# A change to a kernel

A Trainium2 kernel in raw Bass for eight cores. Each change is traced through the code before it is run; then its result is given, and at the end why.

## The inputs

From the reference program:

~~~python
kernel_name = 'mk_adaln_d2_jaxref_r8_e6a54d'
~~~

The reference program's inputs, by name, type and shape, before any split over the cores:

~~~text
L0_attn_x: float32 [8, 512, 128]
L0_attn_W_qkv: float32 [128, 384]
L0_attn_b_qkv: float32 [384]
L0_attn_W_out: float32 [128, 128]
L0_attn_b_out: float32 [128]
L0_ffn_gate_w: float32 [8, 128]
L0_ffn_rms_w: float32 [128]
L0_ffn_W1: float32 [8, 352, 128]
L0_ffn_W2: float32 [8, 352, 128]
L0_ffn_W3: float32 [8, 128, 352]
L0_c: float32 [8, 128]
L0_wmod: float32 [128, 768]
L1_attn_Wq: float32 [128, 128]
L1_attn_bq: float32 [128]
L1_attn_Wk: float32 [128, 128]
L1_attn_bk: float32 [128]
L1_attn_Wv: float32 [128, 1024]
L1_attn_bv: float32 [1024]
L1_attn_gamma: float32 [128]
L1_attn_beta: float32 [128]
L1_ffn_w_gate: float32 [352, 128]
L1_ffn_w_up: float32 [352, 128]
L1_ffn_w_down: float32 [128, 352]
L1_c: float32 [8, 128]
L1_wmod: float32 [128, 768]
~~~

## The kernel

This version passes the check below. Parts that the changes do not touch are left out, as marked.

~~~python
import math
from contextlib import ExitStack
import concourse.bass as bass
from concourse import mybir
F32 = mybir.dt.float32
F32R = mybir.dt.float32r
BF16 = mybir.dt.bfloat16
U32 = mybir.dt.uint32
ALU = mybir.AluOpType
ACT = mybir.ActivationFunctionType
AX = mybir.AxisListType
CORES = 8
P = 128
S, D = 512, 128
TB = S // P
E, DE = 8, 352
EH = E // 2
# ... lines 18 to 24 left out
HALVES = (range(0, TB // 2), range(TB // 2, TB))
BANK = 512
S_BANKS, T_BANKS = 3, 2
RING = S_BANKS + T_BANKS
class Attention:
    def __init__(self, name, heads, causal):
        self.name, self.heads, self.causal = name, heads, causal
        self.dk = D // heads
        self.rows = 2 + 3 * self.dk + (2 if causal else 0)
        self.block = 28 if causal else 64
        self.per = 4 if causal else 2
        assert self.rows <= self.block
        self.used = self.per * self.block
# ... lines 38 to 44 stand in the diff
        self.units = [[(0, 0)], [(1, 0)], [(2, 0), (3, 256)]] if causal else [[(k, 0)] for k in range(TB)]
        starts = [sum(self.width(v) for v in range(u)) for u in range(len(self.units))]
        self.starts, self.columns = starts, starts[-1] + self.width(len(self.units) - 1)
        self.place = {k: (u, starts[u] + c) for u, unit in enumerate(self.units) for k, c in unit}
    def keys(self, q):
        return P * (q + 1) if self.causal else S
    def first_query(self, k):
        return P * k if self.causal else 0
# ... lines 53 to 55 left out
    def tasks(self, early, between):
        order, behind, credit = list(early), [], 0.0
        given, cost = 1.2, {"T": 1.0, "PV": 0.5 if self.causal else 0.8, "OT": 1.0}
# ... lines 59 to 65 left out
        last = len(self.score_tiles) - 1
        for s in range(self.tiles):
            for n, tile in enumerate(self.score_tiles):
                order.append(("S", s, *tile))
# ... lines 70 to 81 left out
                        [("M", self.tiles - 1)] + self.merge(behind, self.second(self.tiles - 1)))
    def causal_tail(self, behind):
        s, g, last = self.tiles - 1, self.groups - 1, len(self.units) - 1
        turned = lambda u: [("T", s * self.per + i, u) for i in range(self.per)]
        before = [task for task in behind if task[0] == "T"]
# ... lines 87 to 113 left out
    def blocks(self, *half):
# ... lines 115 to 117 left out
        self.banks, self.count, self.ready, self.read, self.kinds = banks, len(read), ready, read, kinds
# ... lines 119 to 121 left out
class Slot:
    def __init__(self, slots, layer, *task):
        self.slots, self.n = next((s, s.number[layer, task]) for s in slots if task[0] in s.kinds)
        which = self.n % self.slots.count
        self.bank, self.read = self.slots.banks[:, which, :], self.slots.read[which]
    def wait_free(self, pe):
        wait(pe, self.read, self.n // self.slots.count)
    def made(self, instruction):
        instruction.then_inc(self.slots.ready, 1)
    def wait_ready(self, engine):
        engine.wait_ge(self.slots.ready, self.n + 1)
    def wait_read(self, engine):
        engine.wait_ge(self.read, self.n // self.slots.count + 1)
def columns(half):
    return slice(S // 2 * half, S // 2 * (half + 1))
def wait(engine, semaphore, value):
    if value > 0:
        engine.wait_ge(semaphore, value)
def wait_all(engine, waits):
    for semaphore, value in waits:
        engine.wait_ge(semaphore, value)
# ... lines 143 to 152 stand in the diff
    def keep(self, pe, bank, columns):
        pe.wait_ge(self.ready, 1)
        for first in range(0, columns, BANK):
            n = min(BANK, columns - first)
            self.nc.tensor.matmul(bank[:, 0:n], self.zeros[:, 0:P], self.zeros[:, 0:n], start=True, stop=True)
def spread(row, blocks=TB):
    return row.unsqueeze(1).broadcast_to([P, blocks, row.shape[-1]])
def moments(nc, steps, stats, mv, source, blocks):
    for t in blocks:
        last = nc.vector.bn_stats(stats[:, t, :], source(t))
    steps.then(last)
    for t in blocks:
        last = nc.vector.bn_aggr(mv[:, t, :], stats[:, t, :])
    steps.then(last)
def normalize(nc, out, source, mv, rstd, blocks):
    for t in blocks:
        last = nc.vector.tensor_scalar(out[:, t, :], source[:, t, :], mv[:, t, 0:1], rstd[:, t:t + 1],
                                       ALU.subtract, ALU.mult)
    return last
class Rstd:
    def __init__(self, nc, sem, name, power):
        self.nc, self.power = nc, power
        self.var_ready, self.rstd_ready = sem(f"{name}_var_ready"), sem(f"{name}_rstd_ready")
        self.asked = self.given = 0
    def ask(self, variance, eps):
# ... lines 178 to 183 stand in the diff
        self.given += 1
# ... lines 185 to 202 stand in the diff
WHOLES = 2.0 ** 23 + 8.0
class Quantizer:
    STEPS, SIZE = 8, 4
    def __init__(self, nc, sb, done, width):
        self.nc, self.done = nc, done
# ... lines 208 to 211 left out
    def wait_done(self, engine, use):
        engine.wait_ge(self.done, self.STEPS * (use + 1))
    def scalar(self, act, use, width):
        act.wait_ge(self.done, self.STEPS * use + self.SIZE)
        self.nc.scalar.activation(self.size[:, 0:width], self.z[:, 0:width], ACT.Abs, scale=LEAD)\
            .then_inc(self.done, 1)
    def vector(self, dve, use, n, out, x):
        v, width = self.nc.vector, x.shape[-1]
        blocks = width // FP4
        unit, inverse = self.unit[:, 0:blocks], self.inverse[:, 0:blocks]
        z, size = self.z[:, 0:width], self.size[:, 0:width]
        def split(a):
            return a.rearrange("p (n c) -> p n c", c=FP4)
        def each(a):
            return a.unsqueeze(2).broadcast_to([P, blocks, FP4])
        if n == self.SIZE:
            return
        wait(dve, self.done, self.STEPS * use + n)
        if n == 0:
            last = v.tensor_reduce(unit, split(x), AX.X, ALU.max, apply_absolute_value=True)
        if n == 1:
            last = v.tensor_scalar(unit, unit, 1.0 / 12.0, 0.5e-12, ALU.mult, ALU.max)
        if n == 2:
            last = v.reciprocal(inverse, unit)
        if n == 3:
            last = v.scalar_tensor_tensor(split(z), split(x), BELOW, each(inverse), ALU.mult, ALU.mult)
        if n == 5:
            last = v.scalar_tensor_tensor(z, size, WHOLES, z, ALU.max, ALU.add)
        if n == 6:
            last = v.scalar_tensor_tensor(z, size, WHOLES, z, ALU.max, ALU.subtract)
        if n == 7:
            last = v.scalar_tensor_tensor(split(out), split(z), -1.0, each(unit), ALU.mult, ALU.mult)
        last.then_inc(self.done, 1)
class AttentionPhase:
# ... lines 246 to 248 left out
        self.stats = sb(f"{name}_stats", [P, TB, 6])
        self.mv = sb(f"{name}_mv", [P, TB, 2])
        self.rstd = sb(f"{name}_rstd", [P, TB])
# ... lines 252 to 254 left out
        self.sem = {n: sem(f"{name}_{n}") for n in (
            "masked", "keys_ready", "hn_ready", "high_ready", "max_chain", "max_ready", "t_ready", "p_ready",
            "pv_ready", "ot_ready", "rec_ready")}
# ... lines 258 to 264 left out
        banks, last = self.shared["banks"], self.transposed(self.att.heads - self.att.per, 0)
# ... lines 266 to 272 left out
    def tensor(self, pe, kind, *k):
        nc, att, sh, w, sem = self.nc, self.att, self.shared, self.w, self.sem
        ident = sh["ident"]
        qs, hT, pt, pv = sh["qs"], sh["hT"], sh["pt"], sh["pv"]
        dk = att.dk
        if kind in self.KINDS:
# ... lines 279 to 285 left out
            if kind in ("QB", "KB"):
                if kind == "KB" and k[0] == 0:
                    sh["clock"].keep(pe, pv, att.keep["KB"])
                self.slot("HT", *k).wait_read(pe)
                wait_all(pe, w["qk_ready"])
            if kind in ("Q", "K"):
                if k[0] == 0:
                    sh["clock"].keep(pe, pv, att.keep[kind])
                for half in range(len(HALVES)):
                    self.slot(kind + "B", half).wait_read(pe)
# ... lines 296 to 317 left out
                last = nc.tensor.transpose(bank[:, t * P:(t + 1) * P], sh["hn"][:, t, :], ident[:, :])
# ... lines 319 to 335 left out
        if kind == "S":
            s, n, i = k
            self.slot("Q", s).wait_read(pe)
            h = s * att.per + i
            if i == att.per - 1:
                self.slot("K", s).wait_read(pe)
# ... lines 342 to 350 left out
        if kind == "T":
# ... lines 352 to 354 left out
            if h % att.per == 0 and u == 0:
                self.slot("M", s).wait_read(pe)
            bank, before = self.transposed_bank(n)
            wait(pe, sem["p_ready"], before)
# ... lines 359 to 363 left out
        if kind == "PV":
            g, kb = k
            if kb == 0:
                self.slot("V", 0).wait_read(pe)
                wait_all(pe, w["vaug_ready"])
                wait(pe, sem["ot_ready"], g)
# ... lines 370 to 403 left out
    def scalar(self, act, kind, *k):
        nc, att, sh, w, sem = self.nc, self.att, self.shared, self.w, self.sem
        if kind == "HT":
# ... lines 407 to 409 left out
            scale, bias = w["affine"]
# ... lines 411 to 441 left out
        if kind == "T":
# ... lines 443 to 446 left out
            if h % 4 == 0 and u == 0:
                wait(act, sem["pv_ready"], g - 1)
# ... lines 449 to 452 left out
        if kind == "PV" and k[1] == TB - 1:
# ... lines 454 to 457 left out
            for half in att.halves(g):
                part = slice(att.blocks(*half)[0] * P, (att.blocks(*half)[-1] + 1) * P)
                nc.scalar.activation(sh["ot"][:, part], sh["pv"][:, part], ACT.Copy).then_inc(sem["ot_ready"], 1)
        if kind == "P1":
# ... lines 462 to 464 left out
            nc.scalar.activation(sh["hT"][:, part], slot.bank[:, part], ACT.Copy).then_inc(slot.read, 1)
    def vector(self, dve, kind, *k):
        nc, att, sh, w, sem = self.nc, self.att, self.shared, self.w, self.sem
# ... lines 468 to 473 left out
        if kind in ("QB", "KB"):
            side = int(kind == "KB")
            dve.wait_ge(sem["high_ready"], len(HALVES) * (1 - side) + k[0] + 1)
# ... lines 477 to 480 left out
        if kind == "Q" and k[0] == 0:
# ... lines 482 to 484 left out
            nc.vector.tensor_scalar(qs[:, 0, :], slot.bank, w["q_rows"][:, 0:1], None, ALU.add).then_inc(slot.read, 1)
# ... lines 486 to 505 left out
        if kind == "MP":
            s = k[0]
            for tile in att.score_tiles:
                self.slot("S", s, *tile).wait_read(dve)
# ... lines 510 to 514 left out
            nc.vector.tensor_tensor(parts[:, :, :, 1], self.max[:, s, :, :], parts[:, :, :, 0].bitcast(F32),
                                    ALU.subtract).then_inc(sem["max_ready"], 1)
        if kind == "M":
            s = k[0]
            nc.vector.tensor_tensor(qs[:, s, :], qs[:, s, :].bitcast(F32), bank, ALU.add).then_inc(slot.read, 1)
        if kind == "OT":
            g = k[0]
            if att.causal:
                blocks = att.blocks(*k[1:])
# ... lines 524 to 538 left out
        if kind == "P2":
            wait_all(dve, w["x_biased"])
            part = slice(att.blocks(*k)[0], att.blocks(*k)[-1] + 1)
            nc.vector.tensor_tensor(sh["X"][:, part, :], sh["X"][:, part, :],
                                    bank.rearrange("p (t d) -> p t d", t=TB)[:, part], ALU.add).then_inc(slot.read, 1)
    def by_head(self, h, u):
        return h >= self.att.heads - 4 and u == len(self.att.units) - 1
    def gpsimd(self, pool, kind, *k):
        if kind == "T" and self.att.causal and self.by_head(*k):
            h, u = k
            start = self.att.starts[u]
            p = self.shared["pt"][:, h // 4 % 2, h % 4, start:start + self.att.width(u)]\
                .rearrange("p (k c) -> p k c", c=P)[:, 0:3:2, :]
            pool.wait_ge(self.sem["p_ready"], self.transposed(h, u) + 1)
            self.nc.gpsimd.affine_select(p, p, [[0, 2], [1, P]], ALU.is_ge, 0.0, base=0, channel_multiplier=-1)\
                .then_inc(self.sem["masked"], 1)
        if kind == "T" and self.att.causal and k[0] % 4 == 3:
            att, (h, u) = self.att, k
            g = h // 4
            if self.by_head(h, u):
                return
            pool.wait_ge(self.sem["p_ready"], self.transposed(h, u) + 1)
            for kb, c in att.units[u]:
                start = att.starts[u] + c
                p = self.shared["pt"][:, g % 2, :, start:start + P]
                self.nc.gpsimd.affine_select(p, p, [[0, 4], [1, P]], ALU.is_ge, 0.0, base=0, channel_multiplier=-1)\
                    .then_inc(self.sem["masked"], 1)
class MoePhase:
    def __init__(self, nc, sb, sem, shared, w):
# ... lines 568 to 575 stand in the diff
        self.y_high, self.y_low = sb("moe_y_high", [P, S], F32R), sb("moe_y_low", [P, S], F32R)
        self.logits = sb("moe_logits", [P, TB, E])
        self.best = sb("moe_best", [P, TB, 8])
        self.which = sb("moe_which", [P, TB, 8], U32)
        self.whichf = sb("moe_whichf", [P, TB, 2])
        self.gap, self.half = sb("moe_gap", [P, TB]), sb("moe_half", [P, TB])
        self.pair = sb("moe_pair", [P, TB, 2])
        self.hot = sb("moe_hot", [P, TB, 2, E])
        self.share = sb("moe_share", [P, TB, E])
# ... lines 585 to 603 stand in the diff
                n = 3 * e + c
                wait(pe, sem["hid_ready"], n - 2)
                col = e * DE + c * P
                for out, k in ((self.up, 0), (self.gate, 1)):
# ... lines 608 to 614 stand in the diff
        def finish(e):
            if e % EH == 0:
                pe.wait_ge(w["w3_scaled"], 3 if e == 0 else 6)
            pe.wait_ge(sem["hid_ready"], 3 * (e + 1))
            if e < E - 1:
                wait(pe, sem["down_read"], e)
            else:
                pe.wait_ge(fp4.read, 3)
            for t in range(TB):
                if e == E - 1 and t == TB // 2:
                    last.then_inc(sem["down_ready"], 1)
                    wait(pe, sem["down_read"], e)
                for c in range(3):
                    last = nc.tensor.matmul(self.down_bank(e, t)[:, t * D:(t + 1) * D],
                                            self.hid[0:CH[c], e % 2, c, t * P:(t + 1) * P],
# ... lines 630 to 640 stand in the diff
                                            w["router"][:, :], start=True, stop=True)
                last.then_inc(sem["routed"], 1)
            if e:
                finish(e - 1)
            if e in fp4.TURNS:
                fp4.tensor(pe, fp4.TURNS.index(e))
# ... lines 647 to 657 stand in the diff
                nc.scalar.activation(self.half[:, :], self.gap[:, :], ACT.Tanh, scale=0.5)\
                    .then_inc(sem["half_ready"], 1)
            for c in range(3):
                n = 3 * e + c
                act.wait_ge(sem["ug_ready"], n + 1)
                wait(act, sem["hid_ready"], n - 2)
                nc.scalar.activation(self.silu[0:CH[c], n % 3, :], self.up[0:CH[c], n % 3, :], ACT.Silu)\
                    .then_inc(sem["silu_ready"], 1)
                for weight, step in fp4.steps(n - 1):
                    if step == Quantizer.SIZE - 1:
                        fp4.sizes(act, weight)
# ... lines 669 to 699 stand in the diff
                                             self.misc[:, 0:TB * E].rearrange("p (t e) -> p t e", t=TB)))
            for t in blocks:
                last = nc.vector.max(self.best[:, t, :], self.logits[:, t, :])
            steps.then(last)
            nc.vector.tensor_tensor(self.gap[:, :], self.best[:, :, 1], self.best[:, :, 0], ALU.subtract)\
                .then_inc(sem["gap_ready"], 1)
            for t in blocks:
                last = nc.vector.max_index(self.which[:, t, :], self.best[:, t, :], self.logits[:, t, :])
            steps.then(last)
            steps.then(nc.vector.tensor_copy(self.whichf[:, :, :], self.which[:, :, 0:2]))
            for n in range(2):
                last = nc.vector.tensor_tensor(self.hot[:, :, n, :], spread(w["iota"][:, :]),
                                               self.whichf[:, :, n:n + 1].broadcast_to([P, TB, E]), ALU.is_equal)
            steps.then(last)
# ... lines 714 to 716 left out
            steps.then(nc.vector.tensor_tensor(self.hot[:, :, :, :], self.hot[:, :, :, :],
                                               self.pair[:, :, :].unsqueeze(3).broadcast_to([P, TB, 2, E]), ALU.mult))
            steps.then(nc.vector.tensor_tensor(self.share[:, :, :], self.hot[:, :, 0, :], self.hot[:, :, 1, :],
                                               ALU.add))
        def hidden(e, c):
            n = 3 * e + c
            dve.wait_ge(sem["silu_ready"], n + 1)
            if c == 0:
                wait(dve, sem["down_ready"], e - 1)
            nc.vector.tensor_tensor(self.hid[0:CH[c], e % 2, c, :], self.silu[0:CH[c], n % 3, :],
                                    self.gate[0:CH[c], n % 3, :], ALU.mult).then_inc(sem["hid_ready"], 1)
            for weight, step in fp4.steps(n):
                fp4.vector(dve, weight, step)
        def finish(e):
            if e == 0:
# ... lines 732 to 744 stand in the diff
            if e == 0:
                route()
# ... lines 747 to 760 stand in the diff
        pool.wait_ge(sem["gh_chain"], 1)
        nc.gpsimd.tensor_tensor(X[:, :, :], X[:, :, :], self.gh[:, :, :], ALU.add).then_inc(sem["x_gh_ready"], 1)
class Fp4Weights:
    NAMES = ("wg", "wu", "wd")
    def __init__(self, nc, sb, sem, shared, w, bank):
        self.nc, self.shared, self.w, self.bank = nc, shared, w, bank
        self.quantize = Quantizer(nc, lambda n, *a: sb("w4_" + n, *a), sem("w4_quantized"), 3 * D)
        self.turned, self.read = sem("w4_turned"), sem("w4_read")
# ... lines 769 to 771 left out
    def steps(self, chunk):
        n, piece = divmod(chunk - self.FIRST_CHUNK, len(self.PIECES))
        return [(n, step) for step in self.PIECES[piece]] if 0 <= n < len(self.NAMES) else []
    def vector(self, dve, n, step):
        raw = self.w[self.NAMES[n] + "_raw"]
        if n == 0 and step == 0:
            dve.wait_ge(self.w["raw_loaded"], 16 * 7)
        self.quantize.vector(dve, n, step, raw[:, :], raw[:, :])
    def tensor(self, pe, n):
        raw, ident = self.w[self.NAMES[n] + "_raw"], self.shared["ident"]
        self.quantize.wait_done(pe, n)
        wait(pe, self.read, n)
# ... lines 784 to 790 left out
        last.then_inc(self.turned, 1)
    def sizes(self, act, n):
        self.quantize.scalar(act, n, self.w[self.NAMES[n] + "_raw"].shape[-1])
    def scalar(self, act, n):
        w, bank = self.w[self.NAMES[n]], self.bank
        act.wait_ge(self.turned, n + 1)
        if n < 2:
            self.nc.scalar.activation(w[:, :], bank[:, 0:DE], ACT.Copy).then_inc(self.read, 1)
# ... lines 799 to 802 left out
class Fp4Phase:
# ... lines 804 to 810 left out
        self.stats = sb("f_stats", [P, TB, 6])
        self.mv = sb("f_mv", [P, TB, 2])
        self.rstd = sb("f_rstd", [P, TB])
        self.hn = sb("f_hn", [P, TB, D])
# ... lines 815 to 818 left out
        self.sem = {n: sem(f"f_{n}") for n in (
            "chain", "stored")}
    def slot(self, *task):
        return Slot(self.shared["slots"], "c", *task)
    def half(self, h):
        return range(self.HB * h, self.HB * (h + 1))
    def tensor(self, pe, kind, k, n=0):
        nc, w, sem, ident = self.nc, self.w, self.sem, self.shared["ident"]
# ... lines 827 to 829 left out
        bank = slot.bank
# ... lines 831 to 865 left out
        nc, sem = self.nc, self.sem
# ... lines 867 to 888 left out
    def wait_hidT(self, engine, k):
        if k >= self.HB:
            self.slot("DN", k // self.HB - 1).wait_ready(engine)
    NORM = 5
    def norm(self, dve, k, n):
        nc, w, X, blocks = self.nc, self.w, self.shared["X"], self.half(k)
        part = slice(blocks[0], blocks[-1] + 1)
        attn, mods = self.shared["attn"][:, part, :], w["mods"]
        done = self.sem["chain"]
        if n == 0:
            self.attention.slot("OT", k).wait_read(dve)
        else:
            dve.wait_ge(done, self.NORM * k + n)
# ... lines 902 to 914 left out
        if n == 4:
            w["rstd"].wait(dve, self.asked)
# ... lines 917 to 919 left out
        last.then_inc(done, 1)
    def vector(self, dve, kind, k, n=0):
        nc, w, sem, X = self.nc, self.w, self.sem, self.shared["X"]
        if kind == "F1" and n < self.NORM:
            self.norm(dve, k, n)
        elif kind == "F1":
            if n == self.NORM:
                dve.wait_ge(sem["chain"], self.NORM * (k + 1))
            flat = self.hn[:, self.HB * k:self.HB * (k + 1), :].rearrange("p t d -> p (t d)")
            self.quantize_x.vector(dve, k, n - self.NORM, flat, flat)
        if kind == "FQ":
            if n == 0:
                self.slot("GV", k).wait_read(dve)
            self.quantize_hid[k % self.HB].vector(dve, k // self.HB, n, self.hid[:, k, :], self.hid[:, k, :])
        if kind == "GV":
            slot = self.slot(kind, k)
            self.slot("GU", k).wait_read(dve)
            slot.wait_ready(dve)
            nc.vector.tensor_tensor(self.hid[:, k, :], self.silu[:, k, :], slot.bank[:, 0:DE], ALU.mult)\
                .then_inc(slot.read, 1)
        if kind == "TR" and k == TB - 1:
            slot = self.slot(kind, k)
            slot.wait_ready(dve)
            self.wait_hidT(dve, k)
            src = slot.bank[:, 0:3 * P].rearrange("p (c t) -> p c t", c=3)
            nc.vector.tensor_copy(self.hidT[:, k % 2, 0:2, :], src[:, 0:2, :])
            nc.vector.tensor_copy(self.hidT[0:CH[2], k % 2, 2, :], src[0:CH[2], 2, :]).then_inc(slot.read, 1)
        if kind == "X":
            slot = self.slot("DN", k)
            part = slice(self.HB * k, self.HB * (k + 1))
            slot.wait_ready(dve)
            nc.vector.tensor_tensor(X[:, part, :], X[:, part, :],
                                    slot.bank[:, 0:self.HB * D].rearrange("p (t d) -> p t d", d=D), ALU.add)\
                .then_inc(slot.read, 1)
    def gpsimd(self, pool, kind, k, n=0):
        if kind == "F1" and n == 3:
            part = slice(self.HB * k, self.HB * (k + 1))
            self.w["rstd"].gpsimd(pool, self.rstd[:, part], self.mv[:, part, 1])
# ... lines 958 to 964 left out
def adaln_two_layers(nc, i, out):
    L0, L1 = Attention("a", 16, True), Attention("c", 8, False)
    turned = [("HT", 0), ("HT", 1)]
# ... lines 968 to 978 left out
    at = a_tasks.index(("M", L0.tiles - 1)) + 1
# ... lines 980 to 985 left out
    at = c_tasks.index(("M", L1.tiles - 1)) + 1
# ... lines 987 to 994 left out
    for step in norm[1][4:]:
# ... lines 996 to 1001 left out
    with ExitStack() as ctx:
        def sb(n, shape, dt=F32):
            return ctx.enter_context(nc.sbuf_tensor(n, shape, dt))
        def sem(n):
            return ctx.enter_context(nc.semaphore(n))
        banks = ctx.enter_context(nc.psum_tensor("banks", [P, 8, BANK], F32))[:, :, :]
        layers = [("a", a_tasks), ("c", c_tasks)]
        slots = [Slots(banks[:, 0:S_BANKS, :], sem("scores_ready"), [sem(f"scores{n}_read") for n in range(S_BANKS)],
                       ("MC", "KB", "S", "GU", "GV", "TR"), layers),
                 Slots(banks[:, 6:8, :], sem("misc_ready"), [sem(f"misc{n}_read") for n in range(2)],
                       ("MOD", "HT", "QB", "Q", "K", "V", "M", "OT", "P1", "P2", "XT", "DN"), layers)]
        X = sb("X", [P, TB, D])
        sh = {
            "slots": slots, "banks": banks, "pv": banks[:, 5, :], "X": X,
            "ident": sb("ident", [P, P]), "identr": sb("identr", [P, P], F32R),
            "mask": sb("mask", [P, S]), "consts": sb("consts", [P, 2, P + S], BF16), "sums": sb("sums", [P, SUMS, S], BF16),
            "hn": sb("hn", [P, TB, D]), "hT": sb("hT", [P, S]),
            "parts": sb("parts", [P, 2, 2, S], F32R), "maxparts": sb("maxparts", [P, 2, TB, P], F32R),
# ... lines 1020 to 1026 left out
        mods = sb("mods", [P, 4, 3, D])
# ... lines 1028 to 1031 left out
        ready = {n: sem(f"{n}_ready") for n in
                 ("silu", "a_places", "c_places", "a_scaled", "c_scaled", "mods", "wo", "x_biased", "fold",
                  "a_zeros", "c_zeros", "mask_zeros", "consts_zeros", "c_heads", "raw_zeros", "high",
                  "low", "w3", "wd")}
# ... lines 1036 to 1053 left out
        C = AttentionPhase(nc, sb, sem, L1, dict(sh), c)
        with ExitStack() as until_moe:
# ... lines 1056 to 1067 left out
            with ExitStack() as second:
                def ssb(n, shape, dt=F32):
                    return second.enter_context(nc.sbuf_tensor(n, shape, dt))
                moe = MoePhase(nc, ssb, sem, sh, m)
# ... lines 1072 to 1075 left out
                fp4_weights = Fp4Weights(nc, ssb, sem, sh, f, moe.misc)
        C.shared["pt"] = sb("c_pt", [P, 2, 4, L1.columns])
        fp4 = Fp4Phase(nc, sb, sem, sh, f, C)
        FIRST, PLACES, SECOND, SMALL, RAW, C_FIRST, C_SECOND = 3, 4, 4, 3, 7, 4, 5
        a.update(ident_ready=[(loaded["first"], 16 * FIRST)], qk_ready=[(ready["a_scaled"], 2)],
                 places_ready=[(ready["a_places"], 1), (loaded["places"], 16 * PLACES)],
                 hot_ready=[(loaded["places"], 16 * PLACES)],
                 v_ready=[(loaded["second"], 16 * SECOND)], bv_ready=[(loaded["second"], 16 * SECOND)],
                 mask_ready=[(loaded["mask"], 16), (ready["mask_zeros"], 1)],
                 vaug_ready=[(ready["a_zeros"], 3)], maxparts_ready=[(ready["a_zeros"], 3)],
                 out_ready=[(ready["wo"], 1)], x_biased=[(ready["x_biased"], 1)],
                 affine=(modcol[:, 1:2], modcol[:, 0:1]), affine_ready=[])
        c.update(ident_ready=[], qk_ready=[(ready["c_scaled"], 2)], places_ready=[(ready["c_places"], 1)],
                 hot_ready=[(loaded["c_first"], 16 * C_FIRST)],
                 v_ready=[(ready["fold"], 2)], bv_ready=[(ready["fold"], 2)],
                 heads_ready=[(ready["c_heads"], 4)],
                 vaug_ready=[(ready["c_zeros"], 3)], maxparts_ready=[(ready["c_zeros"], 3)],
                 affine=(c["gamma"][:, 0:1], c["beta"][:, 0:1]), affine_ready=[(loaded["c_second"], 16 * C_SECOND)])
        m.update(small, mods=mods[:, 1], small_loaded=loaded["small"], SMALL=SMALL, low_ready=ready["low"],
                 w3_scaled=ready["w3"])
        f.update(raw_loaded=loaded["raw"], fp4_ready=fp4_weights.read, wd_scaled=ready["wd"], mods=mods[:, 3],
                 )
        column = lambda v: v.rearrange("(p a) -> p a", a=1)
        row = lambda v: v.rearrange("(a n) -> a n", a=1).broadcast_to([P, v.shape[0]])
        power_ready = sem("power_ready")
# ... lines 1101 to 1106 stand in the diff
                .then_inc(ready[f"{n}_scaled"], 1)
            engine.tensor_scalar(w["bqk"][:, 0:1], w["bqk"][:, 0:1], att.scale, None, ALU.mult)\
                .then_inc(ready[f"{n}_scaled"], 1)
        block = ctx.enter_context(nc.Block())
        @block.sync
        def _(sp):
            sp.dma_start(X[:, :, :], i["x"].rearrange("(t p) d -> p t d", p=P)).then_inc(loaded["x"], 16)
            for dst, src in ((a["wqk"][:, :, :], i["a_wqk"]), (a["bqk"][:, :], i["a_bqk"]),
                             (sh["ident"][:, :], i["ident"])):
# ... lines 1116 to 1139 left out
            x_updated.wait_read(sp)
# ... lines 1141 to 1152 left out
        def _(pool):
# ... lines 1154 to 1158 left out
            def low(pool, e):
                cols, raw = slice(e * DE, (e + 1) * DE), slice(e % EH * DE, (e % EH + 1) * DE)
                pool.wait_ge(ready["high"], e + 1)
                nc.gpsimd.tensor_tensor(m["low"][:, :, cols], m["raw"][:, :, raw],
                                        m["high"][:, :, cols].bitcast(F32), ALU.subtract).then_inc(ready["low"], 1)
# ... lines 1164 to 1177 left out
            x_updated.wait_read(pool)
# ... lines 1179 to 1182 left out
            for half in range(2):
                for k in range(3):
                    w3 = m["w3"][0:CH[k], k, half * EH:(half + 1) * EH, :]
                    gate = mods[0:CH[k], 1, 2, :].unsqueeze(1).broadcast_to([CH[k], EH, D])
                    nc.gpsimd.tensor_tensor(w3, w3, gate, ALU.mult).then_inc(ready["w3"], 1)
# ... lines 1188 to 1194 left out
            ones = sh["ident"][:, :].rearrange("p (t a c) -> p a t c", t=2, a=2)
            gate = mods[:, 2, 2, :].rearrange("p (r d) -> p r d", d=L1.dk)
            for t in range(2):
                nc.gpsimd.tensor_tensor(
                    c["heads"][:, :, :, t, 0:L1.dk],
                    ones[:, :, t, 0:L1.dk].unsqueeze(1).broadcast_to([P, 8, 2, L1.dk]),
                    gate.unsqueeze(2).broadcast_to([P, 8, 2, L1.dk]), ALU.mult).then_inc(ready["c_heads"], 1)
                nc.gpsimd.tensor_copy(c["heads"][:, :, :, t, L1.dk],
                                      ones[:, :, t, L1.dk].unsqueeze(1).broadcast_to([P, 8, 2]))\
                    .then_inc(ready["c_heads"], 1)
            pool.wait_ge(fp4_weights.read, 3)
# ... lines 1206 to 1215 stand in the diff
        @block.vector
        def _(dve):
            blocks = range(TB)
            dve.wait_ge(loaded["x"], 16)
            steps = Steps(dve, ln_chain)
            moments(nc, steps, A.stats, A.mv, lambda t: X[:, t, :], blocks)
            rstd.wait(dve, rstd.ask(A.mv[:, :, 1], 1e-5))
            for half in HALVES:
                normalize(nc, sh["hn"], X, A.mv, A.rstd, half).then_inc(A.sem["hn_ready"], 1)
            dve.wait_ge(loaded["first"], 16 * FIRST)
            scale_queries(nc.vector, a, L0, "a")
            for kind, *k in a_tasks:
                if kind == "MC":
                    slot = Slot(slots, "a", kind, *k)
# ... lines 1230 to 1236 left out
                elif kind == "GATES":
                    for n in range(4):
                        Slot(slots, "a", "MOD", n).wait_read(dve)
                    scales, gates, signs = mods[:, :, 1, :], mods[:, :, 2, :], sign[:, :, :]
                    nc.vector.tensor_scalar(scales, scales, 1.0, None, ALU.add).then_inc(ready["mods"], 1)
# ... lines 1242 to 1246 left out
                    nc.vector.tensor_tensor(gates, gates, signs, ALU.mult).then_inc(ready["mods"], 1)
                elif kind == "WO":
                    dve.wait_ge(ready["mods"], 2)
                    dve.wait_ge(loaded["second"], 16 * SECOND)
                    gate = mods[:, 0, 2, :]
                    nc.vector.tensor_tensor(a["wo"][:, :], a["wo"][:, :], gate, ALU.mult).then_inc(ready["wo"], 1)
                    nc.vector.tensor_tensor(a["bo"][:, :], a["bo"][:, :], gate, ALU.mult).then_inc(out_chain, 1)
                    dve.wait_ge(out_chain, 1)
                    nc.vector.tensor_tensor(X[:, :, :], X[:, :, :], spread(a["bo"][:, :]), ALU.add)\
                        .then_inc(ready["x_biased"], 1)
                else:
                    A.vector(dve, kind, *k)
            def later(dve, e):
                if e == 6:
                    dve.wait_ge(loaded["c_second"], 16 * C_SECOND)
# ... lines 1262 to 1277 stand in the diff
                (fp4 if kind in FP4_KINDS else C).vector(dve, kind, *k)
        def preload(n, function):
            nc.scalar.activation(preloaded[:, n:n + 1], power[:, 0:1], function)
        @block.scalar
        def _(act):
            def high(act, e):
                act.wait_ge(loaded["w12_second" if e >= EH else "w12_first"], 32)
                nc.scalar.activation(m["high"][:, :, e * DE:(e + 1) * DE],
                                     m["raw"][:, :, e % EH * DE:(e % EH + 1) * DE], ACT.Copy)\
# ... lines 1287 to 1296 left out
            for kind, *k in a_tasks:
                if kind == "HT":
                    Slot(slots, "a", "MC", 0).wait_read(act)
                if kind == "HIGH":
                    high(act, *k)
                elif kind == "MOD":
                    slot = Slot(slots, "a", kind, *k)
                    slot.wait_ready(act)
                    nc.scalar.activation(mods[:, k[0], :, :].rearrange("p k d -> p (k d)"), slot.bank[:, 0:3 * D],
                                         ACT.Copy).then_inc(slot.read, 1)
# ... lines 1307 to 1316 left out
        def _(pe):
            for kind, *k in a_tasks:
                if kind in ("MC", "MOD"):
# ... lines 1320 to 1327 left out
                    else:
                        n, half = divmod(k[0], 2)
# ... lines 1330 to 1340 left out
def kernel(**inputs):
# ... lines 1342 to 1380 left out
        at, part = np.arange(S), np.arange(S) % P // 32
# ... lines 1382 to 1394 left out
    later = np.triu(np.full((P, P), -1e30, np.float32), 1)
# ... lines 1396 to 1421 left out
~~~

## The check

Each version is built for the chip and then run in the instruction-level simulator with its race detector on. The run must end, and the outputs must be finite and agree with the reference within bounds. A version can fail by a data race, a semaphore race, a deadlock, NaN or inf, wrong values, a read of memory that it has not written, or a refusal by the build. The simulator fills memory that was never written with NaN and refuses most reads of bytes that still belong to an earlier tile.

## Change 1, to the kernel above

~~~diff
--- before.py
+++ after.py
@@ -38,7 +38,7 @@
         self.tiles = heads // self.per
         self.groups = heads // 4
         self.scale = 1.0 / math.sqrt(self.dk)
-        self.keep = {"HT": (22 if causal else 38) * BANK, "M": (3 if causal else 4) * BANK, "KB": (5 if causal else 2) * BANK, "K": 2 * BANK, "Q": BANK,
+        self.keep = {"HT": (22 if causal else 27) * BANK, "M": (3 if causal else 4) * BANK, "KB": (5 if causal else 2) * BANK, "K": 2 * BANK, "Q": BANK,
                      "S": [0] * self.tiles if causal else [2 * BANK, 0, 0, 0]}
         self.score_rows = [[(3, 0)], [(2, 0)], [(1, 0), (0, 256)]] if causal else [[(q, 0)] for q in reversed(range(TB))]
         self.score_tiles = [(n, i) for n in range(len(self.score_rows)) for i in range(self.per)]
@@ -143,10 +143,14 @@
 class Steps:
     def __init__(self, engine, semaphore):
         self.engine, self.semaphore, self.n = engine, semaphore, 0
-    def then(self, instruction):
+    def done(self, instruction):
         self.n += 1
         instruction.then_inc(self.semaphore, 1)
-        self.engine.wait_ge(self.semaphore, self.n)
+        return self.n
+    def wait(self, n):
+        self.engine.wait_ge(self.semaphore, n)
+    def then(self, instruction):
+        self.wait(self.done(instruction))
 class Clock:
     def __init__(self, nc, zeros, ready):
         self.nc, self.zeros, self.ready = nc, zeros, ready
@@ -178,6 +182,10 @@
         self.asked += 1
         self.nc.vector.tensor_scalar(variance, variance, eps, None, ALU.add).then_inc(self.var_ready, 1)
         return self.asked
+    def ask_mean(self, total, scale, eps):
+        self.asked += 1
+        self.nc.vector.tensor_scalar(total, total, scale, eps, ALU.mult, ALU.add).then_inc(self.var_ready, 1)
+        return self.asked
     def wait(self, dve, asked):
         dve.wait_ge(self.rstd_ready, asked)
     def gpsimd(self, pool, out, variance):
@@ -185,18 +193,18 @@
         pool.wait_ge(self.var_ready, self.given)
         self.nc.gpsimd.tensor_tensor(out, variance, self.power[:, 0:variance.shape[-1]], ALU.pow)\
             .then_inc(self.rstd_ready, 1)
-def modulated_norm(nc, dve, steps, rstds, out, source, stats, mv, rstd, mods, blocks):
-    moments(nc, steps, stats, mv, lambda t: source[:, t, :], blocks)
-    asked = rstds.ask(mv[:, blocks[0]:blocks[-1] + 1, 1], 1e-5)
+def centre(nc, steps, out, source, mv, mods, blocks):
     for t in blocks:
         last = nc.vector.scalar_tensor_tensor(out[:, t, :], source[:, t, :], mv[:, t, 0:1], mods[:, 1, :],
                                               ALU.subtract, ALU.mult)
-    steps.then(last)
-    rstds.wait(dve, asked)
+    return steps.done(last)
+def shift(nc, out, rstd, mods, blocks):
     for t in blocks:
         last = nc.vector.scalar_tensor_tensor(out[:, t, :], out[:, t, :], rstd[:, t:t + 1], mods[:, 0, :],
                                               ALU.mult, ALU.add)
     return last
+def span(half):
+    return slice(half[0], half[-1] + 1)
 LOWEST = -3.0e38
 BELOW = 1.0 - 2.0 ** -22
 LEAD = 2.0 ** 22 - 2.0
@@ -568,8 +576,9 @@
         self.nc, self.shared, self.w = nc, shared, w
         banks = shared["banks"]
         self.up, self.gate, self.down, self.misc = banks[:, 0:3, :], banks[:, 3:6, :], banks[:, 6, :], banks[:, 7, :]
-        self.stats = sb("moe_stats", [P, 2, TB, 6])
-        self.mv = sb("moe_mv", [P, 2, TB, 2])
+        self.stats = sb("moe_stats", [P, TB, 6])
+        self.mv = sb("moe_mv", [P, TB, 2])
+        self.squares = sb("moe_squares", [P, TB])
         self.rstd = sb("moe_rstd", [P, 2, TB])
         self.h = sb("moe_h", [P, TB, D])
         self.gh, self.yn, self.yT = shared["attn"], shared["hn"], shared["hT"]
@@ -585,19 +594,22 @@
         self.silu = sb("moe_silu", [P, 3, S])
         self.hid = sb("moe_hid", [P, 2, 3, S])
         self.sem = {n: sem(f"moe_{n}") for n in (
-            "chain", "h_ready", "yn_ready", "yT_ready", "y_high_ready", "y_low_ready", "turned", "routed",
+            "chain", "h_ready", "squares_ready", "yn_ready", "yT_ready", "y_high_ready", "y_low_ready", "turned", "routed",
             "gap_ready", "half_ready", "gh_chain", "x_gh_ready", "ug_ready", "silu_ready", "hid_ready",
-            "down_ready", "down_read")}
+            "down_ready", "down_read", "x_ready")}
+    def turned_bank(self, half):
+        return (self.misc, self.down)[half]
     def down_bank(self, e, t):
         return self.misc if e == E - 1 and t < TB // 2 else self.down
     def tensor(self, pe, fp4):
         nc, w, sem, ident = self.nc, self.w, self.sem, self.shared["ident"]
         keep, idle = self.shared["clock"].keep, self.shared["pv"]
-        keep(pe, idle, 34 * BANK)
-        for t in range(TB):
-            pe.wait_ge(sem["yn_ready"], 1 + t // 2)
-            last = nc.tensor.transpose(self.misc[:, t * P:(t + 1) * P], self.yn[:, t, :], ident[:, :])
-        last.then_inc(sem["turned"], 1)
+        keep(pe, idle, 20 * BANK)
+        for n, half in enumerate(HALVES):
+            pe.wait_ge(sem["yn_ready"], n + 1)
+            for t in half:
+                last = nc.tensor.transpose(self.turned_bank(n)[:, t * P:(t + 1) * P], self.yn[:, t, :], ident[:, :])
+            last.then_inc(sem["turned"], 1)
         def expert(e):
             pe.wait_ge(w["low_ready"], e + 1)
             for c in range(3):
@@ -608,7 +620,7 @@
                     for p, (weight, y) in enumerate(((w["high"], self.y_high), (w["low"], self.y_high),
                                                      (w["high"], self.y_low))):
                         if n == 0 and p == 2:
-                            pe.wait_ge(sem["y_low_ready"], 1)
+                            pe.wait_ge(sem["y_low_ready"], len(HALVES))
                         last = nc.tensor.matmul(out[0:CH[c], n % 3, :], weight[:, k, col:col + CH[c]], y[:, :],
                                                 start=p == 0, stop=p == 2)
                 last.then_inc(sem["ug_ready"], 1)
@@ -630,11 +642,11 @@
                                             w["w3"][0:CH[c], c, e, :], start=c == 0, stop=c == 2)
             last.then_inc(sem["down_ready"], 1)
         keep(pe, idle, 2 * BANK)
-        pe.wait_ge(sem["y_high_ready"], 1)
+        pe.wait_ge(sem["y_high_ready"], len(HALVES))
         for e in range(E):
             expert(e)
             if e == 0:
-                pe.wait_ge(sem["yT_ready"], 1)
+                pe.wait_ge(sem["yT_ready"], len(HALVES))
                 pe.wait_ge(w["small_loaded"], 16 * w["SMALL"])
                 for t in range(TB):
                     last = nc.tensor.matmul(self.misc[:, t * E:(t + 1) * E], self.yT[:, t * P:(t + 1) * P],
@@ -647,11 +659,18 @@
         finish(E - 1)
     def scalar(self, act, fp4, later):
         nc, w, sem = self.nc, self.w, self.sem
-        act.wait_ge(sem["turned"], 1)
+        for n, half in enumerate(HALVES):
+            act.wait_ge(sem["h_ready"], n + 1)
+            for t in half:
+                last = nc.scalar.activation(self.gh[:, t, :], self.h[:, t, :], ACT.Square,
+                                            accum_out=self.squares[:, t:t + 1])
+            last.then_inc(sem["squares_ready"], 1)
         act.wait_ge(w["small_loaded"], 16 * w["SMALL"])
-        nc.scalar.activation(self.y_high[:, :], self.misc, ACT.Copy, scale=w["rms"][:, 0:1])\
-            .then_inc(sem["y_high_ready"], 1)
-        nc.scalar.activation(self.yT[:, :], self.misc, ACT.Copy, scale=w["rms"][:, 0:1]).then_inc(sem["yT_ready"], 1)
+        for out, ready in ((self.y_high, "y_high_ready"), (self.yT, "yT_ready")):
+            for n in range(len(HALVES)):
+                act.wait_ge(sem["turned" if out is self.y_high else "y_low_ready"], n + 1)
+                nc.scalar.activation(out[:, columns(n)], self.turned_bank(n)[:, columns(n)], ACT.Copy,
+                                     scale=w["rms"][:, 0:1]).then_inc(sem[ready], 1)
         for e in range(E):
             if e == 1:
                 act.wait_ge(sem["gap_ready"], 1)
@@ -669,31 +688,39 @@
             later(act, e)
             if e in fp4.TURNS:
                 fp4.scalar(act, fp4.TURNS.index(e))
-    def vector(self, dve, fp4, later):
+    def vector(self, dve, fp4, later, after):
         nc, w, sem, X = self.nc, self.w, self.sem, self.shared["X"]
         mods = w["mods"]
         steps = Steps(dve, sem["chain"])
         blocks = range(TB)
-        modulated_norm(nc, dve, steps, w["rstd"], self.h, X, self.stats[:, 0], self.mv[:, 0], self.rstd[:, 0], mods,
-                       blocks).then_inc(sem["h_ready"], 1)
-        dve.wait_ge(sem["h_ready"], 1)
+        stats, mv, rstd = self.stats, self.mv, self.rstd
         asked = []
-        for half in HALVES:
-            moments(nc, steps, self.stats[:, 1], self.mv[:, 1], lambda t: self.h[:, t, :], half)
-            mean, variance = (self.mv[:, 1, half[0]:half[-1] + 1, n] for n in range(2))
-            steps.then(nc.vector.tensor_tensor(mean, mean, mean, ALU.mult))
-            steps.then(nc.vector.tensor_tensor(variance, variance, mean, ALU.add))
-            asked.append(w["rstd"].ask(variance, 1e-6))
+        for half, updated in zip(HALVES, w["x_updated"]):
+            updated.wait_read(dve)
+            moments(nc, steps, stats, mv, lambda t: X[:, t, :], half)
+            asked.append(w["rstd"].ask(mv[:, span(half), 1], 1e-5))
+        dve.wait_ge(w["mods_ready"], 2)
+        centred = [centre(nc, steps, self.h, X, mv, mods, half) for half in HALVES]
+        for half, n, step in zip(HALVES, asked, centred):
+            steps.wait(step)
+            w["rstd"].wait(dve, n)
+            shift(nc, self.h, rstd[:, 0], mods, half).then_inc(sem["h_ready"], 1)
+        asked = []
+        for n, half in enumerate(HALVES):
+            dve.wait_ge(sem["squares_ready"], n + 1)
+            asked.append(w["rstd"].ask_mean(self.squares[:, span(half)], 1.0 / D, 1e-6))
         for half, n in zip(HALVES, asked):
             w["rstd"].wait(dve, n)
             for t in half:
-                last = nc.vector.tensor_scalar(self.yn[:, t, :], self.h[:, t, :], self.rstd[:, 1, t:t + 1], None,
+                last = nc.vector.tensor_scalar(self.yn[:, t, :], self.h[:, t, :], rstd[:, 1, t:t + 1], None,
                                                ALU.mult)
             last.then_inc(sem["yn_ready"], 1)
-        dve.wait_ge(sem["y_high_ready"], 1)
-        dve.wait_ge(sem["yT_ready"], 1)
-        nc.vector.tensor_tensor(self.y_low[:, :], self.yT[:, :], self.y_high[:, :].bitcast(F32), ALU.subtract)\
-            .then_inc(sem["y_low_ready"], 1)
+        for n, half in enumerate(HALVES):
+            dve.wait_ge(sem["y_high_ready"], n + 1)
+            cols = columns(n)
+            nc.vector.scalar_tensor_tensor(self.y_low[:, cols], self.turned_bank(n)[:, cols], w["rms"][:, 0:1],
+                                           self.y_high[:, cols].bitcast(F32), ALU.mult, ALU.subtract)\
+                .then_inc(sem["y_low_ready"], 1)
         def route():
             dve.wait_ge(sem["routed"], 1)
             steps.then(nc.vector.tensor_copy(self.logits[:, :, :],
@@ -732,13 +759,19 @@
                 dve.wait_ge(sem["x_gh_ready"], 1)
             dve.wait_ge(sem["down_ready"], e + 1)
             for t in range(TB):
-                if e == E - 1 and t == TB // 2:
-                    dve.wait_ge(sem["down_ready"], e + 2)
                 y = self.down_bank(e, t)[:, t * D:(t + 1) * D]
                 last = nc.vector.scalar_tensor_tensor(X[:, t, :], y, self.share[:, t, e:e + 1], X[:, t, :],
                                                       ALU.mult, ALU.add)
             last.then_inc(sem["down_read"], 1)
             dve.wait_ge(sem["down_read"], e + 1)
+        def last_half(n):
+            dve.wait_ge(sem["down_ready"], E + n)
+            if n == 0:
+                dve.wait_ge(sem["down_read"], E - 1)
+            for t in HALVES[n]:
+                last = nc.vector.scalar_tensor_tensor(X[:, t, :], self.down_bank(E - 1, t)[:, t * D:(t + 1) * D],
+                                                      self.share[:, t, E - 1:E], X[:, t, :], ALU.mult, ALU.add)
+            last.then_inc(sem["x_ready"], 1)
         for e in range(E):
             for c in range(3):
                 hidden(e, c)
@@ -747,14 +780,16 @@
             later(dve, e)
             if e:
                 finish(e - 1)
-        finish(E - 1)
+        for n in range(len(HALVES)):
+            last_half(n)
+            after(n)
     def gpsimd(self, pool):
         nc, sem, X, mods = self.nc, self.sem, self.shared["X"], self.w["mods"]
-        self.w["rstd"].gpsimd(pool, self.rstd[:, 0, :], self.mv[:, 0, :, 1])
         for half in HALVES:
-            part = slice(half[0], half[-1] + 1)
-            self.w["rstd"].gpsimd(pool, self.rstd[:, 1, part], self.mv[:, 1, part, 1])
-        pool.wait_ge(sem["y_low_ready"], 1)
+            self.w["rstd"].gpsimd(pool, self.rstd[:, 0, span(half)], self.mv[:, span(half), 1])
+        for half in HALVES:
+            self.w["rstd"].gpsimd(pool, self.rstd[:, 1, span(half)], self.squares[:, span(half)])
+        pool.wait_ge(sem["y_low_ready"], len(HALVES))
         pool.wait_ge(self.w["mods_ready"], 2)
         nc.gpsimd.tensor_tensor(self.gh[:, :, :], self.h[:, :, :], spread(mods[:, 2, :]), ALU.mult)\
             .then_inc(sem["gh_chain"], 1)
@@ -1101,6 +1136,7 @@
         rstd = Rstd(nc, sem, "rstd", power)
         m["rstd"] = f["rstd"] = rstd
         m["mods_ready"] = ready["mods"]
+        m["x_updated"] = [Slot(slots, "a", "P2", n) for n in range(len(HALVES))]
         x_updated = Slot(slots, "a", "P2", 1)
         def scale_queries(engine, w, att, n):
             engine.tensor_scalar(w["wqk"][:, 0, :], w["wqk"][:, 0, :], att.scale, None, ALU.mult)\
@@ -1206,10 +1242,8 @@
             nc.gpsimd.tensor_tensor(f["wd"][:, 0:2, :], f["wd"][:, 0:2, :], spread(mods[:, 3, 2, :], 2), ALU.mult)
             nc.gpsimd.tensor_tensor(f["wd"][0:CH[2], 2, :], f["wd"][0:CH[2], 2, :], mods[0:CH[2], 3, 2, :], ALU.mult)\
                 .then_inc(ready["wd"], 1)
-            rstd.gpsimd(pool, C.rstd[:, :], C.mv[:, :, 1])
-            for half in HALVES:
-                part = slice(half[0], half[-1] + 1)
-                rstd.gpsimd(pool, C.rstd[:, part], C.mv[:, part, 1])
+            for half in 2 * HALVES:
+                rstd.gpsimd(pool, C.rstd[:, span(half)], C.mv[:, span(half), 1])
             for kind, *k in c_tasks:
                 if kind in FP4_KINDS:
                     fp4.gpsimd(pool, kind, *k)
@@ -1262,16 +1296,20 @@
                     for w, wide in ((c["wv"], wv_wide), (c["bv"], bv_wide)):
                         nc.vector.tensor_reduce(w[:, :], wide[:, :].rearrange("p (n k) -> p n k", k=8), AX.X, ALU.add)\
                             .then_inc(ready["fold"], 1)
-            x_updated.wait_read(dve)
-            dve.wait_ge(ready["mods"], 2)
-            moe.vector(dve, fp4_weights, later)
-            hn = sh["hn"]
-            steps.then(modulated_norm(nc, dve, steps, rstd, hn, X, C.stats, C.mv, C.rstd, mods[:, 2], blocks))
-            asked = []
-            for half in HALVES:
+            hn, first_asked, second_asked = sh["hn"], [], []
+            def first_moments(n):
+                half = HALVES[n]
+                dve.wait_ge(moe.sem["x_ready"], n + 1)
+                moments(nc, steps, C.stats, C.mv, lambda t: X[:, t, :], half)
+                first_asked.append(rstd.ask(C.mv[:, span(half), 1], 1e-5))
+            moe.vector(dve, fp4_weights, later, first_moments)
+            for half, n in zip(HALVES, first_asked):
+                steps.wait(centre(nc, steps, hn, X, C.mv, mods[:, 2], half))
+                rstd.wait(dve, n)
+                steps.then(shift(nc, hn, C.rstd, mods[:, 2], half))
                 moments(nc, steps, C.stats, C.mv, lambda t: hn[:, t, :], half)
-                asked.append(rstd.ask(C.mv[:, half[0]:half[-1] + 1, 1], 1e-5))
-            for half, n in zip(HALVES, asked):
+                second_asked.append(rstd.ask(C.mv[:, span(half), 1], 1e-5))
+            for half, n in zip(HALVES, second_asked):
                 rstd.wait(dve, n)
                 normalize(nc, hn, hn, C.mv, C.rstd, half).then_inc(C.sem["hn_ready"], 1)
             for kind, *k in c_tasks:
~~~

### Trace

1. The hunks in order.
 - `keep["HT"]` for layer c goes from 38 to 27 banks of filler matmuls.
 - `Steps` gains `done` and `wait`; `then` is composed of both.
 - `Rstd.ask_mean` is added.
 - `modulated_norm` becomes `centre` and `shift`; `span` is new.
 - `moe_stats` and `moe_mv` lose a factor of 2, and `moe_squares` [P,TB] is added.
 - Semaphores `squares_ready` and `x_ready` are added.
 - `turned_bank(0)` is misc (bank 7) and `turned_bank(1)` is down (bank 6); `turned`, `y_high_ready`, `yT_ready` and `y_low_ready` now count to 2.
 - ACT computes sums of squares into `squares`, with `gh` as scratch.
 - DVE works by halves and computes y_low straight from PSUM.
 - `finish(E-1)` becomes `last_half(n)` with a callback `after(n)`.
 - Pool's rstd calls are split by half, in the MoE and before layer c.
 - `x_updated` for both P2 slots goes into `m`.
 - Layer c's first moments move into the callback.

2. `Steps.then` calls `done`, which increments n, attaches the increment and returns n, then waits for n. That equals the old code. The keep counts change only how many matmuls go to bank 5.

3. Do the rstd requests match Pool's services in order? In the MoE DVE asks mv half 0, mv half 1, squares half 0, squares half 1. Pool serves `self.rstd[:, 0, span]` for both halves, then `self.rstd[:, 1, span]` from squares: 4 against 4. For layer c DVE asks in `first_moments(0)`, `first_moments(1)`, then half 0 and half 1 inside the loop. Pool's `for half in 2 * HALVES` gives 0,1,0,1: 4 against 4. Later fp4 requests therefore keep matching numbers. Only DVE raises `var_ready` and only Pool raises `rstd_ready`.

4. MoE entry on DVE. `updated.wait_read(dve)` for P2 0 and then P2 1. Could moe_stats, written after only the first wait, overlay memory still in use by layer a? DVE has already passed every a task in program order, including P2 1's wait on its bank, so the PE matmuls and the ACT copy behind it are complete. The body of `blocks` is left out, but the second wait stands before the second moments. `mods_ready` 2 is waited for before `centre` reads `mods`.

5. h. `centre` half 0 gets step s and half 1 gets s+1. `steps.wait(s)` and the rstd wait precede `shift` of half 0; s+1 precedes half 1. Each shift increments `h_ready`, to 1 and 2. ACT waits n+1, reads h, and writes `gh` and one column of `squares` per t. DVE waits `squares_ready` n+1 before `ask_mean`, which makes sum/128 + 1e-6 in place. The old value was mean² + variance + 1e-6, the same quantity. DVE then reads h for yn. The old wait on `h_ready` is gone, but `squares_ready` 2 implies `h_ready` 2 through ACT.

6. Is ACT's scratch in `gh` (the attention buffer) safe? Its earlier readers are the P1 transposes, finished before P2 1, which precedes `h_ready` 1 through DVE. Its next writer is Pool, after `y_low_ready` 2. That follows `y_high_ready`, which ACT raises after the squares. No overlap remains.

7. The transposes. PE waits `yn_ready` 1 and writes t=0,1 to bank 7 columns 0:256; it waits 2 and writes t=2,3 to bank 6 columns 256:512. `columns(0)` and `columns(1)` are the same ranges. Earlier occupants of banks 6 and 7 were read before `yn_ready` 1, because DVE waited for both P2 slots.

8. Bank collisions among PE, ACT and DVE, which the Trainium skill's PSUM page says include read against read.
 - ACT y_high half 0 reads bank 7 after `turned` 1, while PE may write bank 6.
 - DVE y_low half 0 reads bank 7 after `y_high_ready` 1, while ACT may read bank 6.
 - ACT yT half 0 reads bank 7 only after `y_low_ready` 1; meanwhile DVE may read bank 6, after `y_high_ready` 2.
 - ACT yT half 1 reads bank 6 after `y_low_ready` 2.
 
 Each bank has one user at a time.

9. Operands of y_low: in0 in PSUM, `rms` a [P,1] pointer, in1 in SBUF. That is one PSUM tensor input. `rms` is loaded before ACT passes `small_loaded`, and `y_high_ready` carries that to DVE. The value is bank·rms − y_high, as before.

10. Can PE overwrite too soon? The router writes bank 7 after `yT_ready` 2. `finish(0)` writes bank 6 after expert(1), behind `y_low_ready` 2 and `yT_ready` 2. Is there a cycle? y_low needs ACT's y_high and the transposes only; yT needs y_low; PE's first two products need `y_high_ready` 2 and `low_ready`. None needs a later instruction of its own chain. Part of Pool's order is left out; ACT formerly entered at `turned`, a later point of the same chain than `h_ready`.

11. Down sums. PE raises `down_ready` to 7 by finish(6), to 8 at t=2 of finish(7), and to 9 at its end. `last_half(0)` waits 8 and reads bank 7; `last_half(1)` waits 9 and reads bank 6. PE's entry to bank 6 is `wait(pe, sem["down_read"], 7)`, met by DVE's finish(6). `down_read` now ends at 7; the printed PE waits reach at most 7 and `last_half` waits for E-1 = 7. A wait for 8 in omitted lines is not visible. X is ordered after finish(6) by that same wait.

12. `after(0)`: waits `x_ready` 1, takes moments of X half 0 into C.stats and C.mv, and asks. Meanwhile PE may still write bank 6, which this does not touch. `after(1)` waits 2. These C tiles are allocated from `sb` before `until_moe`, so they do not overlay MoE tiles.

13. Layer c loop. Half 0: centre, wait for the step, rstd wait f0, shift, then moments of hn overwrite C.mv half 0. Its readers are done: centre by step, Pool's f0 by the rstd wait. s0 then makes Pool rewrite C.rstd half 0, after `steps.then(shift…)`. Half 1's shift reads disjoint columns. `normalize` waits s0 and s1. Later reuse of banks 6 and 7 or of freed MoE memory by c's attention follows `hn_ready`, which now follows both `last_half` calls. The filler in bank 5 follows PE's `hid_ready` 24.

14. Space: 192+64 bytes per partition become 96+32+16, a decrease. Two semaphores are added; the full total is not printed.

15. No fault found. The riskiest new access is the sharing of banks 6 and 7 by ACT and DVE during y_high, y_low and yT; the wait on `"turned" if out is self.y_high else "y_low_ready"` closes it. The remaining doubt is in omitted lines, such as a hidden wait on `down_read` 8. The version is expected to pass.

Verdict before the run: it passes the check (chance of passing: 87 in 100).

### Result

The version passed the check. It also gave the right result on a Trainium2 chip.

## Why change 1 passed

A near version failed with a data race:

~~~text
PsumBankConflict: PSUM bank conflict (core 0): Activation READ(banks) and the earlier DVE READ(banks) both use PSUM bank 7, partitions 0-31, and nothing orders them: the earlier instruction is DVE instruction #214 and engine Activation is only synchronized with DVE instructions through #213.
[cut]
~~~

From that version to this one:

~~~diff
--- before.py
+++ after.py
@@ -669,5 +669,5 @@
         for out, ready in ((self.y_high, "y_high_ready"), (self.yT, "yT_ready")):
             for n in range(len(HALVES)):
-                act.wait_ge(sem["turned"], n + 1)
+                act.wait_ge(sem["turned" if out is self.y_high else "y_low_ready"], n + 1)
                 nc.scalar.activation(out[:, columns(n)], self.turned_bank(n)[:, columns(n)], ACT.Copy,
                                      scale=w["rms"][:, 0:1]).then_inc(sem[ready], 1)
~~~

The riskiest place is the new y_low. It used to subtract two SBUF tensors, so ACT alone read bank 7 there. Now DVE reads `self.turned_bank(n)[:, columns(n)]` from PSUM, and ACT reads the same bank again for `yT`.

For half 0, DVE starts after `y_high_ready` 1. In the near version ACT's yT copy waited only for `turned` 1, which it had already met for y_high. Nothing then ordered ACT's second read of bank 7 after DVE's read. The message says this: Activation READ and the earlier DVE READ in bank 7, with ACT synchronized with DVE only through #213. DVE #214 is likely y_low half 0 and the ACT read likely yT half 0, since the message names no tile.

The passing version waits for `"turned" if out is self.y_high else "y_low_ready"`. yT half 0 follows y_low half 0, and half 1 in bank 6 follows `y_low_ready` 2. The other order holds too, as y_low half n waits for `y_high_ready` n+1.

The deciding rule is in the message and on the skill's PSUM page: two engines may not use one bank × quadrant at once, reads against reads included. The near version on a chip: not run.

The trace in hindsight. Step 8 decided it: it took ACT's and DVE's reads bank by bank and rested yT half 0 on `y_low_ready` 1, which is exactly what the near version lacked. Step 15 named this as the riskiest access and quoted the line that closes it. Step 1 leaves out the MoE filler, `34 * BANK` to `20 * BANK`, which touches only bank 5. Steps 4, 10 and 11 met left-out lines (the body of `blocks`, part of Pool's order, a possible wait for `down_read` 8); the pass settles that none of these breaks the check, and the separate chip run gave the right result.

To carry over. When an elementwise step is changed to read PSUM directly instead of an SBUF copy, list every other engine's read of that bank and find a wait that orders each pair, read against read included.
